# A change to a kernel

A Trainium2 kernel in raw Bass. Each change is traced through the code before it is run; then its result is given, and at the end why.

## The inputs

From the reference program:

~~~python
kernel_name = 'mk_decoder_preln_d2_seqx_r8_749c0c'
~~~

The reference program's inputs, by name, type and shape:

~~~text
x: float32 [4, 256, 256]
ctx_2048: float32 [4, 256, 256]
mask_BxS2_ik0: int32 [4, 256]
L0_attn_Wq: float32 [256, 32, 64]
L0_attn_bq: float32 [32, 64]
L0_attn_Wk: float32 [256, 8, 64]
L0_attn_bk: float32 [8, 64]
L0_attn_Wv: float32 [256, 8, 64]
L0_attn_bv: float32 [8, 64]
L0_attn_Wo: float32 [32, 64, 256]
L0_attn_bo: float32 [256]
L0_attn_sinks: float32 [32]
L0_xattn_Wq: float32 [256, 256]
L0_xattn_bq: float32 [256]
L0_xattn_Wk: float32 [256, 256]
L0_xattn_bk: float32 [256]
L0_xattn_Wv: float32 [256, 256]
L0_xattn_bv: float32 [256]
L0_xattn_Wo: float32 [256, 256]
L0_xattn_bo: float32 [256]
L0_xattn_ln_gamma: float32 [256]
L0_xattn_ln_beta: float32 [256]
L0_xattn_residual_scale: float32 []
L0_ffn_router_weight: float32 [8, 256]
L0_ffn_gate_up_proj: float32 [8, 352, 256]
L0_ffn_down_proj: float32 [8, 256, 176]
L0_ffn_sh_gate_w: float32 [704, 256]
L0_ffn_sh_up_w: float32 [704, 256]
L0_ffn_sh_down_w: float32 [256, 704]
L0_ffn_shared_gate_w: float32 [1, 256]
L1_attn_wq: float32 [2048, 256]
L1_attn_bq: float32 [2048]
L1_attn_wk: float32 [2048, 256]
L1_attn_bk: float32 [2048]
L1_attn_wv: float32 [2048, 256]
L1_attn_bv: float32 [2048]
L1_attn_wo: float32 [256, 2048]
L1_attn_bo: float32 [256]
L1_attn_ln_g: float32 [256]
L1_attn_ln_b: float32 [256]
L1_xattn_Wh: float32 [2, 128, 128]
L1_xattn_wg_w: float32 [256, 256]
L1_xattn_wo_w: float32 [256, 256]
L1_xattn_gn_gamma: float32 [256]
L1_xattn_gn_beta: float32 [256]
L1_ffn_W_q: float32 [256, 128]
L1_ffn_keys: float32 [2, 64, 64]
L1_ffn_down_embed: float32 [512, 256]
L1_ffn_up_embed: float32 [512, 256]
L1_ffn_gate_w: float32 [256, 1024]
L1_ffn_up_w: float32 [256, 1024]
L1_ffn_down_w: float32 [1024, 256]
~~~

## The kernel

This version passes the check below. Parts that the changes do not touch are left out, as marked.

~~~python
from contextlib import ExitStack
import numpy as np
import concourse.bass as bass
import concourse.mybir as mybir
from concourse.alu_op_type import AluOpType as ALU
F32 = mybir.dt.float32
F32R = mybir.dt.float32r
BF16 = mybir.dt.bfloat16
U32 = mybir.dt.uint32
ACT = mybir.ActivationFunctionType
AX = mybir.AxisListType
P = 128
B, S, D = 4, 256, 256
# ... lines 14 to 16 left out
NC = 512
NH2 = T // NC
LN_EPS = 1e-5
# ... lines 20 to 44 left out
class Kernel:
# ... lines 46 to 48 left out
        self.xn = self.sb(ctx, "xn", [P, NT, D])
# ... lines 50 to 58 left out
    def place(self, ctx, *groups, side=None):
        for group in groups:
            self.arrived[group] = self.nc.alloc_semaphore(name=group + "_arrived")
# ... lines 62 to 71 left out
    def sb(self, ctx, name, shape, dt=F32):
        return ctx.enter_context(self.nc.sbuf_tensor("sb_" + name, shape, dt))
    def ps(self, ctx, name, n=NC):
        return ctx.enter_context(self.nc.psum_tensor(name, [P, n], F32))
    def sem(self, name):
        s = self.nc.alloc_semaphore(name=name)
        self.sems.append(s)
        return s
# ... lines 80 to 96 left out
HALF = NT // 2
def row_stats(nc, dve, k, src, done, turn, half):
    tiles = range(half * HALF, (half + 1) * HALF)
    for t in tiles:
        nc.vector.bn_stats(k.stats[:, t, :], src[:, t, :]).then_inc(done, 1)
    dve.wait_ge(done, (turn * 2 + half) * 2 * HALF + HALF)
    for t in tiles:
        nc.vector.bn_aggr(k.mv[:, t, :], k.stats[:, t, :]).then_inc(done, 1)
def root_ready(turn, half):
    return 1 + 2 * (turn * 2 + half + 1)
def row_scale(nc, dve, k, src, dst, rstd_ready, turn, half, out_sem):
    dve.wait_ge(rstd_ready, root_ready(turn, half))
    for t in range(half * HALF, (half + 1) * HALF):
        nc.vector.tensor_scalar(dst[:, t, :], src[:, t, :], k.mv[:, t, 0:1], k.rstd[:, t:t + 1],
                                ALU.subtract, ALU.mult).then_inc(out_sem, 1)
def row_scale_by(nc, dve, k, src, by, plus, mid, dst, done, rstd_ready, turn, half, mid_sem, count, out_sem):
    tiles = range(half * HALF, (half + 1) * HALF)
    dve.wait_ge(done, (turn * 2 + half + 1) * 2 * HALF)
# ... lines 115 to 117 left out
    dve.wait_ge(rstd_ready, root_ready(turn, half))
# ... lines 119 to 122 left out
def norm_rows(nc, dve, k, src, dst, done, rstd_ready, turn, out_sem):
    for half in range(2):
        row_stats(nc, dve, k, src, done, turn, half)
    for half in range(2):
        row_scale(nc, dve, k, src, dst, rstd_ready, turn, half, out_sem)
def set_exponent(nc, k, rstd_ready):
    nc.gpsimd.memset(k.minus_half[:, :], -0.5).then_inc(rstd_ready, 1)
def inverse_root(nc, pool, k, done, rstd_ready, turn, eps=LN_EPS, halves=range(2)):
    for half in halves:
        cols = slice(half * HALF, (half + 1) * HALF)
        pool.wait_ge(done, (turn * 2 + half + 1) * 2 * HALF)
        nc.gpsimd.tensor_scalar(k.ve[:, cols], k.mv[:, cols, 1], eps, None, ALU.add).then_inc(rstd_ready, 1)
        pool.wait_ge(rstd_ready, root_ready(turn, half) - 1)
        nc.gpsimd.tensor_tensor(k.rstd[:, cols], k.ve[:, cols], k.minus_half[:, cols], ALU.pow).then_inc(rstd_ready, 1)
def turn_half(nc, pe, k, banks, xn_ready, base, turned, h):
    per = NC // P
    for t in range(per):
        pe.wait_ge(xn_ready, base + h * per + t + 1)
# ... lines 141 to 147 left out
def attention_0(nc, k, src):
    with ExitStack() as ctx:
# ... lines 150 to 155 left out
        both = parts("wo", [P, 2 * KD * D])
# ... lines 157 to 176 left out
        OT = [parts(f"OT{i}", [P, NC]) for i in range(2)]
        pS = [k.ps(ctx, f"a0_pS{i}") for i in range(A0_R)]
        pT, pO, pY, pp = (k.ps(ctx, "a0_" + n) for n in ("pT", "pO", "pY", "pp"))
        v_bank = [pT, pO]
        sem = lambda name: k.sem("a0_" + name)
        wk_in, wv_in, w_in, wo_in = sem("wk_in"), sem("wv_in"), [sem("w_in0"), sem("w_in1")], [sem("wo_in0"), sem("wo_in1")]
        first_kr, kr_in = [sem("first_kr0"), sem("first_kr1")], [sem("kr_in0"), sem("kr_in1")]
        ln, xn_ready, turned, xT_ready, x_high = sem("ln"), sem("xn_ready"), sem("turned"), sem("xT_ready"), sem("x_high")
        proj, roped, summed, k_summed = sem("proj"), sem("roped"), sem("summed"), sem("k_summed")
        valued, v_ready, ns_ready, column = sem("valued"), sem("v_ready"), sem("ns_ready"), sem("column")
        scored, maxed, probs, rec_ready, normed = (sem("scored"), sem("maxed"), sem("probs"), sem("rec_ready"),
                                                   sem("normed"))
        turnedP, PT_ready, weighed, OT_high, OT_ready = (sem("turnedP"), sem("PT_ready"), sem("weighed"), sem("OT_high"),
                                                         sem("OT_ready"))
        projected, added, bo_in, rstd_ready = sem("projected"), sem("added"), sem("bo_in"), sem("rstd_ready")
# ... lines 192 to 194 left out
        def halves(G):
# ... lines 196 to 250 left out
        def _(pool):
# ... lines 252 to 301 left out
            pool.wait_ge(xn_ready, NT)
# ... lines 303 to 320 left out
        def _(act):
            def w_to_high(G, par):
                act.wait_ge(w_in[par], halves(G))
# ... lines 324 to 326 left out
            def wo_to_high(G, par):
                act.wait_ge(wo_in[par], halves(G))
                if G < 2:
                    act.wait_ge(proj, FIRST + G * len(LATER))
                else:
                    act.wait_ge(projected, (G - 1) * NB)
# ... lines 333 to 336 left out
            for j in (0, 2, 1, 3):
                act.wait_ge(turned, (j % NH2) + 1)
                high_of(nc, part_of(k.xs[0], j), pS[j][:, :]).then_inc(x_high, 1)
            act.wait_ge(wv_in, 32)
            high_of(nc, wvs[0][:, :], wv).then_inc(wv_high, 1)
            def exps(G, b, h):
# ... lines 343 to 353 left out
                out.then_inc(probs, 1)
            def evac_PT(G, b, h):
# ... lines 356 to 358 left out
                nc.scalar.copy(PT[h], pT[:, :]).then_inc(PT_ready, 1)
            def high_OT(G, b):
                act.wait_ge(weighed, G * (2 * NB) + (2 * b + 2))
                if some(G, b, 2):
                    act.wait_ge(projected, G * NB + (b - 1))
                high_of(nc, OT[b % 2][0][:, :], pO[:, :]).then_inc(OT_high, 1)
# ... lines 365 to 394 left out
        def _(dve):
            dve.wait_ge(k.x_in, 16 * NT)
            norm_rows(nc, dve, k, k.x, k.xn, ln, rstd_ready, 0, xn_ready)
            for i, j in enumerate((0, 2, 1, 3)):
                dve.wait_ge(x_high, i + 1)
                low_of(nc, part_of(k.xs[1], j), pS[j][:, :], part_of(k.xs[0], j)).then_inc(xT_ready, 1)
# ... lines 401 to 416 left out
            def rope_queries(G, par, c):
# ... lines 418 to 422 left out
                rope(n, tq, w[par][:, A0_NQ + c % 2:A0_NQ + c % 2 + 1], c % 2 == 0, summed, half if half else None)
# ... lines 424 to 427 left out
            def sinks(G, par):
                dve.wait_ge(w_in[par], halves(G))
# ... lines 430 to 437 left out
            def maxima(G, par, b, h):
                if h == 0:
                    dve.wait_ge(scored, G * NB + (b + 1))
                if some(G, b, 1):
                    dve.wait_ge(probs, G * (A0_R * NB) + (A0_R * (b - 1) + h + 1))
# ... lines 443 to 446 left out
                for qt in range(2):
                    out = nc.vector.tensor_tensor_reduce(
                        nS[:, h, qt, 0:S], pS[h][:, qt * S:(qt + 1) * S], wmask[:, qt, :], -1.0,
                        nsink[par][:, h:h + 1], ALU.add, ALU.min, nm[b % 2][:, h, qt:qt + 1])
                out.then_inc(maxed, 1)
            def invert(G, b, p):
                dve.wait_ge(probs, G * (A0_R * NB) + (A0_R * b + 2 * p + 2))
# ... lines 454 to 457 left out
            def low_OT(G, b):
                dve.wait_ge(OT_high, G * NB + (b + 1))
                low_of(nc, OT[b % 2][1][:, :], pO[:, :], OT[b % 2][0][:, :]).then_inc(OT_ready, 1)
            def add_y(G, b):
                dve.wait_ge(projected, G * NB + (b + 1))
# ... lines 463 to 511 left out
        def _(pe):
            k.wait(pe, "ident")
            turn_rows(nc, pe, k, pS, xn_ready, 0, turned)
# ... lines 515 to 542 left out
            def scores(G, par, b):
                if G == 0 and b % 2 == 0:
                    pe.wait_ge(first_kr[b // 2], 16 * KEY_COPIES)
                if b == 0:
                    if G >= 1:
                        pe.wait_ge(kr_in[par], 16 * KEY_COPIES * ((G + 1) // 2))
                    pe.wait_ge(summed, sums_no(G, 0) + 1)
                if b == 2:
                    pe.wait_ge(summed, sums_no(G, 1) + 1)
                if some(G, b, 1):
                    pe.wait_ge(maxed, G * (A0_R * NB) + A0_R * b)
                for qt in range(2):
                    for e in range(2):
                        for h in range(A0_R):
                            strip = slice(32 * h, 32 * h + 32)
                            c = b * S + qt * P
                            out = nc.tensor.matmul(pS[h][:, qt * S:(qt + 1) * S], qT[par][e][strip, c:c + P],
# ... lines 560 to 573 left out
            def weigh(G, b, p):
                pe.wait_ge(PT_ready, G * (A0_R * NB) + (A0_R * b + 2 * p + 2))
                if p == 0 and some(G, b, 1):
                    pe.wait_ge(OT_ready, G * NB + b)
# ... lines 578 to 582 left out
            def project_out(G, par, b, qt):
                if qt == 0:
                    if b == 0:
                        pe.wait_ge(wo_split, G + 1)
                    pe.wait_ge(OT_ready, G * NB + (b + 1))
                    if some(G, b, 1):
                        pe.wait_ge(added, G * NB + b)
                for p in range(2):
                    out = split_product(nc, pY[:, qt * D:(qt + 1) * D],
                                        [g[:, p * S + qt * P:p * S + (qt + 1) * P] for g in OT[b % 2]],
                                        [g[:, p * D:(p + 1) * D] for g in wos[par]], start=(p == 0), stop=(p == 1))
                if qt == 1:
                    out.then_inc(projected, 1)
# ... lines 596 to 642 left out
                project_out(G, 1, NB - 2, qt)
            weigh(G, NB - 1, 1)
            for qt in range(2):
# ... lines 646 to 652 stand in the diff
    if begun:
        ln, rstd_ready, xn_ready = begun.ln, begun.rstd_ready, begun.xn_ready
    else:
        ln, rstd_ready, xn_ready = sem("ln"), sem("rstd_ready"), sem("xn_ready")
    def on_vector(dve):
        if begun:
            row_scale(nc, dve, k, k.x, k.xn, rstd_ready, 0, 1, xn_ready)
        else:
            norm_rows(nc, dve, k, k.x, k.xn, ln, rstd_ready, 0, xn_ready)
    def on_gpsimd(pool):
        if begun:
            inverse_root(nc, pool, k, ln, rstd_ready, 0, eps, halves=(1,))
        else:
            set_exponent(nc, k, rstd_ready)
            inverse_root(nc, pool, k, ln, rstd_ready, 0, eps)
    def on_tensor(pe):
        turn_rows(nc, pe, k, banks, xn_ready, 0, turned)
        if whole:
            pe.wait_ge(xT_ready, 4)
    high_ready, low_ready = (sem("high_ready"), sem("low_ready")) if split else (None, None)
    def part(tile, j):
        return tile[:, j // NH2, (j % NH2) * NC:(j % NH2 + 1) * NC]
    BY_HALF = (0, 2, 1, 3)
    def on_scalar(act):
        for j in BY_HALF:
            act.wait_ge(turned, (j % NH2) + 1)
            if whole:
                nc.scalar.copy(part(k.xT, j), banks[j][:, :]).then_inc(xT_ready, 1)
            if split:
                high_of(nc, part(k.xs[0], j), banks[j][:, :]).then_inc(high_ready, 1)
    def lows_on_vector(dve):
        for i, j in enumerate(BY_HALF):
            dve.wait_ge(high_ready, i + 1)
            low_of(nc, part(k.xs[1], j), part(k.xT, j) if whole else banks[j][:, :], part(k.xs[0], j))\
                .then_inc(low_ready, 1)
    if split:
        return on_vector, on_gpsimd, on_tensor, on_scalar, lows_on_vector, low_ready
    return on_vector, on_gpsimd, on_tensor, on_scalar, (ln, rstd_ready, xn_ready, xT_ready)
X0_H, X0_D = 16, 16
X0_SLOT = 32
X0_ROWS = P // X0_SLOT
X0_QUADS = X0_H // X0_ROWS
X0_PAIRS = B * X0_QUADS * 2
X0_RING = 8
X0_CLIP = 50.0
def cross_attention_0(nc, k, src):
    with ExitStack() as ctx:
# ... lines 700 to 711 left out
        v = sb("v", [P, NT, X0_H, X0_SLOT])
        PT = [sb(f"PT{i}", [P, 2, 2, S]) for i in range(X0_RING)]
        oT = [sb(f"oT{i}", [P, NC]) for i in range(2)]
        rec = sb("rec", [P, 2, X0_H])
        O = [sb(f"O{i}", [P, X0_H, X0_D]) for i in range(2)]
        OT = sb("OT", [P, 2, KD, P])
        delta = k.xn
        pS = [k.ps(ctx, f"x0_pS{i}", 2 * NC) for i in range(3)]
# ... lines 720 to 725 stand in the diff
        ones_set = sem("ones_set")
        consts, qbias_ready, keyed, k_out, valued, v_out = (sem("consts"), sem("qbias_ready"), sem("keyed"),
                                                            sem("k_out"), sem("valued"), sem("v_out"))
        proj, q_out = sem("proj"), sem("q_out")
        scored, probs, clipped, weighed = sem("scored"), sem("probs"), sem("clipped"), sem("weighed")
        oT_ready, turnedT, rec_ready, O_ready, turnedO, OT_ready = (sem("oT_ready"), sem("turnedT"), sem("rec_ready"),
                                                                    sem("O_ready"), sem("turnedO"), sem("OT_ready"))
        projected, shaped, scaled = sem("projected"), sem("shaped"), sem("scaled")
        stated, rooted, mid, summed = sem("stated"), sem("rooted"), sem("mid"), sem("summed")
# ... lines 735 to 737 left out
        def half_of(bank, i):
            return bank[:, i * S:(i + 1) * S]
        END = X0_PAIRS + 24
# ... lines 741 to 744 left out
        def _(pool):
# ... lines 746 to 748 left out
            pool.wait_ge(xn_ready, NT)
            for t in range(NT):
                nc.gpsimd.tensor_tensor(k.x[:, t, :], k.x[:, t, :], rows[:, 3, :], ALU.add).then_inc(shaped, 1)
            def root(b):
                tiles = slice(2 * b, 2 * b + 2)
                pool.wait_ge(stated, 4 * b + 4)
                nc.gpsimd.tensor_scalar(k.ve[:, tiles], k.mv[:, tiles, 1], LN_EPS, None, ALU.add).then_inc(rooted, 1)
# ... lines 756 to 763 stand in the diff
            for m in range(KD):
                for half in range(NH2):
                    act.wait_ge(keyed, 2 * m + half + 1)
                    nc.scalar.activation(kT[:, m, half * NC:(half + 1) * NC], front[2 * m + half], ACT.Identity,
                                         bias=cols[:, 2 + m:3 + m]).then_inc(k_out, 1)
            on_scalar(act)
            def queries_out(b):
# ... lines 771 to 775 left out
                for e in range(2):
                    for m in range(KD):
                        out = nc.scalar.activation(qz[b % 2][:, e, m, :], half_of(pc, m), ACT.Identity,
                                                   bias=qbias[:, e, m:m + 1], scale=hmask[:, e:e + 1])
                out.then_inc(q_out, 1)
            def exps(n):
# ... lines 782 to 784 left out
                nc.scalar.activation(PT[n % X0_RING][:, :, :, :].rearrange("p h c s -> p (h c s)"), pS[n % 3][:, :],
                                     ACT.Exp).then_inc(probs, 1)
            def evac_o(u):
                act.wait_ge(weighed, 2 * u + 2)
                if u >= 2:
                    act.wait_ge(turnedT, 2 * (u // 2))
                nc.scalar.copy(oT[u % 2][:, :], pO[:, :]).then_inc(oT_ready, 1)
            def evac_OT(b):
# ... lines 793 to 799 stand in the diff
                    exps(n)
                for b in range(B):
                    if n == 8 * b + 3 and b + 1 < B:
# ... lines 803 to 805 left out
                for u in range(2 * B):
# ... lines 807 to 809 left out
        def _(dve):
# ... lines 811 to 821 left out
            bv = rows[:, 0, :].rearrange("p (h n) -> p h n", h=X0_H)
            def values_out(b):
                dve.wait_ge(valued, b + 1)
                for kt in range(2):
                    bank = pO if b == 1 else pc
                    nc.vector.tensor_tensor(v[:, 2 * b + kt, :, 0:X0_D],
                                            half_of(bank, kt).rearrange("p (h n) -> p h n", h=X0_H),
                                            bv, ALU.add).then_inc(v_out, 1)
            def clip(n):
                b = quad(n // 2)[0]
                dve.wait_ge(probs, n + 1)
# ... lines 833 to 835 left out
                                                  bound[:, 2 * b + kt:2 * b + kt + 1], ALU.max, ALU.min)
                out.then_inc(clipped, 1)
# ... lines 838 to 844 stand in the diff
                    dve.wait_ge(turnedO, b)
                nc.vector.tensor_tensor(O[qt][:, :, :], o[:, :, 0:X0_D],
                                        rec[:, qt, :].rearrange("p (h o) -> p h o", o=1).to_broadcast([P, X0_H, X0_D]),
                                        ALU.mult).then_inc(O_ready, 1)
# ... lines 849 to 855 stand in the diff
                dve.wait_ge(scaled, b + 1)
                for t in (2 * b, 2 * b + 1):
                    nc.vector.bn_stats(k.stats[:, t, :], delta[:, t, :]).then_inc(stated, 1)
# ... lines 859 to 862 left out
                for t in (2 * b, 2 * b + 1):
                    nc.vector.scalar_tensor_tensor(out=delta[:, t, :], in0=delta[:, t, :], scalar=k.mv[:, t, 0:1],
                                                   in1=rows[:, 2, :], op0=ALU.subtract, op1=ALU.mult).then_inc(mid, 1)
            def add_normed(b):
# ... lines 867 to 869 left out
                for t in (2 * b, 2 * b + 1):
                    nc.vector.scalar_tensor_tensor(out=k.x[:, t, :], in0=delta[:, t, :], scalar=k.rstd[:, t:t + 1],
                                                   in1=k.x[:, t, :], op0=ALU.mult, op1=ALU.add).then_inc(summed, 1)
# ... lines 873 to 875 left out
            for n in range(END):
                if n < X0_PAIRS:
                    clip(n)
                for b in range(B):
# ... lines 880 to 882 left out
                        normalise(b, 0)
                    if n == 8 * b + 12:
# ... lines 885 to 893 stand in the diff
            k.wait(pe, "ctx")
            for m in range(KD):
                for half in range(NH2):
                    for d in range(KD):
                        out = nc.tensor.matmul(front[2 * m + half], w[:, 1, d, m * P:(m + 1) * P],
                                               cT[:, d, half * NC:(half + 1) * NC], start=(d == 0), stop=(d == KD - 1))
                    out.then_inc(keyed, 1)
            def project_values(b):
# ... lines 902 to 905 left out
                for kt in range(2):
                    for d in range(KD):
                        out = nc.tensor.matmul(half_of(pO if b == 1 else pc, kt),
# ... lines 909 to 915 left out
            def project_queries(b):
                if b == 0:
                    pe.wait_ge(v_out, 2)
                elif b == 1:
                    pe.wait_ge(q_out, 1)
                elif b == 2:
# ... lines 922 to 924 left out
                for m in range(KD):
                    for d in range(KD):
                        out = nc.tensor.matmul(half_of(pc, m), w[:, 0, d, m * P:(m + 1) * P],
                                               k.xT[:, d, b * S:(b + 1) * S], start=(d == 0), stop=(d == KD - 1))
                out.then_inc(proj, 1)
            def scores(Q):
# ... lines 931 to 933 left out
                if Q >= 1:
                    pe.wait_ge(probs, max(2 * Q - 1, 1))
                for kt in range(2):
                    for r in range(X0_ROWS):
                        strip = slice(r * X0_SLOT, (r + 1) * X0_SLOT)
                        at = (r % 2) * NC + kt * S
                        out = nc.tensor.matmul(pS[(2 * Q + r // 2) % 3][:, at:at + S],
# ... lines 941 to 944 left out
            def weigh(Q):
# ... lines 946 to 950 left out
                elif Q % X0_QUADS == 0:
# ... lines 952 to 961 left out
            def turn_oT(b, qt):
                if qt == 0:
# ... lines 964 to 992 stand in the diff
                if Q < X0_PAIRS // 2:
                    scores(Q)
                for b in range(B):
                    if Q == 4 * b + 6:
                        turn_oT(b, 0)
                if 0 <= Q - 2 < X0_PAIRS // 2:
                    weigh(Q - 2)
                for b in range(B):
                    if Q == 4 * b + 1 and b + 1 < B:
# ... lines 1002 to 1016 left out
def experts_0(nc, k, src):
    with ExitStack() as ctx:
# ... lines 1019 to 1041 left out
        pg = [k.ps(ctx, f"m0_pg{i}") for i in range(2)]
        pu = [k.ps(ctx, f"m0_pu{i}") for i in range(2)]
        acc = [k.ps(ctx, f"m0_acc{i}") for i in range(4)]
        table = nc.dram_tensor("m0_table", (M0_COLS, M0_PER, T), F32, kind="Internal").ap()
# ... lines 1046 to 1052 stand in the diff
        few_out, second_cw = sem("few_out"), sem("second_cw")
        logits, lg_ready, routed, gates, comb_ready = (sem("logits"), sem("lg_ready"), sem("routed"),
                                                       sem("gates"), sem("comb_ready"))
        turnedC, combT_ready, table_out = sem("turnedC"), sem("combT_ready"), sem("table_out")
# ... lines 1057 to 1061 left out
        LAST = M0_TILES - 1
        PAIRS = (M0_TILES - 3) // 2
        assert M0_TILES == 3 + 2 * PAIRS
        def tiles(eng, step):
# ... lines 1066 to 1070 left out
            step(LAST, LAST % 2)
        def early(n, count):
            return isinstance(n, int) and n < count
        def arrivals(n, par, ahead=1):
            return 16 * (n // 2 + 1 - ahead) if isinstance(n, int) else n * 8 + (16 - 16 * ahead - 8 * par)
        @block.sync
        def _(sp):
# ... lines 1078 to 1085 left out
            sp.dma_start(table, spread_rows).then_inc(table_out, 16)
            rows = table.rearrange("e g t -> (e g) t")
            def weights_of(n, par):
                sp.dma_start(cw[par][:, :], per_granule(rows, n)).then_inc(cw_in[par], 16)
            def step(n, par):
                sp.wait_ge(gu_split, n + 1)
# ... lines 1092 to 1097 stand in the diff
                    .then_inc(dn_in[par], 16)
# ... lines 1099 to 1105 stand in the diff
            step(LAST - 2, LAST % 2)
        @block.gpsimd
        def _(pool):
# ... lines 1109 to 1111 left out
        def _(act):
            def gate_up_high(n, par):
                if early(n, 2):
                    k.wait(act, "m0")
                else:
                    act.wait_ge(gu_in[par], arrivals(n, par))
                    act.wait_ge(gated, 2 * n - 2)
                high_of(nc, gus[par][0][:, :], gu[par][:, :]).then_inc(gu_high, 1)
            def down_high(n, par):
                if early(n, 2):
                    k.wait(act, "m0")
                else:
                    act.wait_ge(dn_in[par], arrivals(n, par))
                    act.wait_ge(down_done, n - 1)
# ... lines 1126 to 1138 stand in the diff
                    if not early(n, 1):
                        act.wait_ge(up_done, 2 * n + h - 1)
                    nc.scalar.activation(sg[h][:, :], pg[h][:, :], ACT.Silu).then_inc(silu_done, 1)
# ... lines 1142 to 1147 left out
        def _(dve):
            def gate_up_low(n, par):
                dve.wait_ge(gu_high, n + 1)
                low_of(nc, gus[par][1][:, :], gu[par][:, :], gus[par][0][:, :]).then_inc(gu_split, 1)
# ... lines 1152 to 1156 left out
                    dve.wait_ge(h_high, 2 * n + h + 1)
                    half = slice(h * NC, (h + 1) * NC)
                    low_of(nc, hs[par][1][:, half], hT[h][:, :], hs[par][0][:, half]).then_inc(h_split, 1)
# ... lines 1160 to 1165 stand in the diff
                .then_inc(lg_ready, 1)
            dve.wait_ge(lg_ready, 1)
            for t in range(NT):
# ... lines 1169 to 1198 left out
            def times_up(n, par):
                for h in range(2):
# ... lines 1201 to 1203 left out
                    nc.vector.tensor_tensor(hu[h][:, :], sg[h][:, :], pu[h][:, :], ALU.mult).then_inc(up_done, 1)
            def times_combine(n, par):
# ... lines 1206 to 1208 left out
                for h in range(2):
                    dve.wait_ge(up_done, 2 * n + h + 1)
                    if not early(n, 1):
                        dve.wait_ge(h_split, 2 * n + h - 1)
# ... lines 1213 to 1219 stand in the diff
                down_low(n, par)
                h_low(n, par)
            tiles(dve, step)
# ... lines 1223 to 1228 left out
        def _(pe):
            k.wait(pe, "m0")
# ... lines 1231 to 1236 left out
            def gate_up(n, par):
                pe.wait_ge(gu_split, n + 1)
                for h in range(2):
# ... lines 1240 to 1243 left out
                    for bank, off in ((pg[h], 0), (pu[h], D)):
# ... lines 1245 to 1274 left out
            gate_up(LAST, LAST % 2)
            down(LAST - 1, 1 - LAST % 2)
            down(LAST, LAST % 2, last=True)
def attention_1(nc, k, src):
    with ExitStack() as ctx:
# ... lines 1280 to 1306 left out
        OT = [parts(f"OT{i}", [P, 2 * P]) for i in range(2)]
        pp = [k.ps(ctx, f"a1_pp{i}") for i in range(2)]
        pS = [k.ps(ctx, f"a1_pS{i}") for i in range(2)]
# ... lines 1310 to 1312 left out
        turn_banks = [pS[0], pS[1], pT, pO[0]]
        sem = lambda name: k.sem("a1_" + name)
# ... lines 1315 to 1319 left out
        ln, rstd_ready, centred, xn_ready = sem("ln"), sem("rstd_ready"), sem("centred"), sem("xn_ready")
# ... lines 1321 to 1324 left out
        scored, maxed, probs, turnedP, PT_ready = (sem("scored"), sem("maxed"), sem("probs"),
                                                   sem("turnedP"), sem("PT_ready"))
        weighed, rec_ready = sem("weighed"), sem("rec_ready")
        OT_ready, projected, added = sem("OT_ready"), sem("projected"), sem("added")
# ... lines 1329 to 1344 left out
        def more(H, n):
            return not isinstance(H, int) or H + n < A1_H
        def before(H, c, n):
            return isinstance(H, int) and A1_U * H + c < n
        def w_arrived(eng, H, par):
            if isinstance(H, int):
# ... lines 1351 to 1354 left out
        def wo_arrived(eng, H, par):
            if not isinstance(H, int):
                eng.wait_ge(wo_in[par], H * 8 + 8 * par)
            elif H >= 1:
# ... lines 1359 to 1367 left out
        def _(sp):
            sp.dma_start(wo[1][:, :], src["a1_wo"][1]).then_inc(wo_in[1], 16)
            def of_head(tile, name, h):
                part = src[name][h] if isinstance(h, int) else src[name][bass.ds(h, 1)].rearrange("g p n -> p (g n)")
# ... lines 1372 to 1393 left out
        def _(pool):
            set_exponent(nc, k, rstd_ready)
            exponents = k.minus_half[:, :].rearrange("p (a n) -> p a n", a=2)
            for half in range(2):
                cols = slice(half * HALF, (half + 1) * HALF)
                pool.wait_ge(ln, (half + 1) * 2 * HALF)
                nc.gpsimd.tensor_scalar(spread2[:, 0, cols], k.mv[:, cols, 1], LN_EPS, None, ALU.add)
                nc.gpsimd.tensor_scalar(spread2[:, 1, cols], k.mv[:, cols, 1], 1.0 + LN_EPS, LN_EPS * LN_EPS,
                                        ALU.mult, ALU.add).then_inc(rstd_ready, 1)
                pool.wait_ge(rstd_ready, root_ready(0, half) - 1)
                nc.gpsimd.tensor_tensor(root2[:, :, cols], spread2[:, :, cols], exponents, ALU.pow).then_inc(rstd_ready, 1)
# ... lines 1405 to 1439 left out
        def _(act):
# ... lines 1441 to 1447 left out
            def wo_to_high(H, par):
                wo_arrived(act, H, par)
                if not (isinstance(H, int) and H < 2):
                    act.wait_ge(projected, (H - 1) * A1_U)
# ... lines 1452 to 1477 left out
            def step(H, par, first=False, last=False, drain=False):
                for b in range(A1_U if not drain else 1):
# ... lines 1480 to 1485 left out
                    if not drain:
# ... lines 1487 to 1491 left out
                        nc.scalar.activation(Pm[b % 2][:, P:3 * P], nS[b % 2][:, P:3 * P], ACT.Exp,
                                             bias=nm[b % 2][:, 1:2], scale=-1.0, accum_out=den[b][:, 1:2])\
                            .then_inc(probs, 1)
# ... lines 1495 to 1505 left out
                    if exists(H, b, 1, first, drain):
                        h, u, _ = after(H, b, 1)
                        act.wait_ge(weighed, h * A1_U + (u + 1))
                        high_of(nc, OT[u % 2][0][:, :], pO[u % 2][:, 0:2 * P]).then_inc(OT_high, 1)
# ... lines 1510 to 1515 left out
        def _(dve):
# ... lines 1517 to 1519 left out
            for half in range(2):
                dve.wait_ge(ln, (half + 1) * 2 * HALF)
# ... lines 1522 to 1524 left out
            for half in range(2):
                cols = slice(half * HALF, (half + 1) * HALF)
                dve.wait_ge(rstd_ready, root_ready(0, half))
                dve.wait_ge(centred, (half + 1) * HALF)
# ... lines 1529 to 1531 left out
                for t in range(half * HALF, (half + 1) * HALF):
                    nc.vector.scalar_tensor_tensor(out=k.xn[:, t, :], in0=k.xn[:, t, :], scalar=root2[:, 1, t:t + 1],
                                                   in1=rows[:, 1, :], op0=ALU.mult, op1=ALU.add).then_inc(xn_ready, 1)
# ... lines 1535 to 1546 left out
            def maxima(H, b):
                dve.wait_ge(scored, H * A1_U + (b + 1))
                if not before(H, b, 2):
                    dve.wait_ge(probs, H * A1_U + (b - 1))
                dve.sem_inc(gate, 1)
# ... lines 1552 to 1566 left out
            def invert(H, u):
                dve.wait_ge(probs, H * A1_U + (u + 1))
# ... lines 1569 to 1571 left out
            def add_y(H, u):
                dve.wait_ge(projected, H * A1_U + (u + 1))
# ... lines 1574 to 1581 left out
            def low_OT(H, u):
                dve.wait_ge(OT_high, H * A1_U + (u + 1))
                low_of(nc, OT[u % 2][1][:, :], pO[u % 2][:, 0:2 * P], OT[u % 2][0][:, :]).then_inc(OT_ready, 1)
# ... lines 1585 to 1615 left out
        def _(pe):
# ... lines 1617 to 1652 left out
            def turn_P(H, u):
                pe.wait_ge(probs, H * A1_U + (u + 1))
# ... lines 1655 to 1659 left out
            def weigh(H, par, u):
                pe.wait_ge(PT_ready, H * A1_U + (u + 1))
                pe.wait_ge(v_ready, H * 2 + (u + 1 - 2 * par))
                if not before(H, u, 2):
                    pe.wait_ge(OT_ready, H * A1_U + (u - 1))
# ... lines 1665 to 1669 left out
            def project_out(H, par, u):
                pe.wait_ge(OT_ready, H * A1_U + (u + 1))
# ... lines 1672 to 1678 left out
                out.then_inc(projected, 1)
# ... lines 1680 to 1704 left out
def retention_1(nc, k, src):
    with ExitStack() as ctx:
# ... lines 1707 to 1720 left out
        sem = lambda name: k.sem("x1_" + name)
        on_vector, on_gpsimd, on_tensor, on_scalar, (ln, rstd_ready, _, _) = \
            norm_and_turn(nc, k, ctx, "x1", bb)
        filled, moved, ones_set = sem("filled"), sem("moved"), sem("ones_set")
        scored, raw_ready, A_ready, weighed, O_ready = (sem("scored"), sem("raw_ready"), sem("A_ready"),
                                                        sem("weighed"), sem("O_ready"))
# ... lines 1727 to 1729 left out
        projected, added = sem("projected"), sem("added")
        following = k.norm_of_f1
# ... lines 1732 to 1735 left out
        def _(pool):
# ... lines 1737 to 1739 left out
            pool.sem_inc(following.rstd_ready, 1)
            inverse_root(nc, pool, k, following.ln, following.rstd_ready, 0, halves=(0,))
        @block.scalar
        def _(act):
# ... lines 1744 to 1765 left out
            for half in range(2):
                for h in range(X1_H):
                    act.wait_ge(weighed, X1_H * half + h + 1)
                    nc.scalar.copy(O[:, half * HALF:(half + 1) * HALF, h * P:(h + 1) * P],
                                   ba[X1_H * half + h][:, :].rearrange("p (t n) -> p t n", t=HALF)).then_inc(O_ready, 1)
            for g in (2, 3):
                move_gate(g)
            for j in (0, 2, 1, 3):
                act.wait_ge(turned, (j % NH2) + 1)
                nc.scalar.copy(k.xT[:, j // NH2, (j % NH2) * NC:(j % NH2 + 1) * NC], bb[j][:, :]).then_inc(mT_ready, 1)
        @block.vector
        def _(dve):
# ... lines 1778 to 1793 left out
            dve.wait_ge(shaped, 2 * HALF)
            dve.wait_ge(O_ready, 2)
# ... lines 1796 to 1798 left out
            dve.wait_ge(O_ready, 4)
# ... lines 1800 to 1803 left out
            for n, t in enumerate(range(HALF, NT)):
                dve.wait_ge(shifted, n + 1)
                nc.vector.tensor_tensor(k.xn[:, t, :], k.xn[:, t, :], W[:, t, :], ALU.mult).then_inc(mixed, 1)
            def add(g):
                dve.wait_ge(projected, g + 1)
# ... lines 1809 to 1820 left out
            dve.wait_ge(following.ln, 4 * HALF)
        @block.tensor
        def _(pe):
# ... lines 1824 to 1886 left out
            for g in range(4):
                if g % 2 == 0:
                    turn_half(nc, pe, k, bb, mixed, 0, turned, g // 2)
                    pe.wait_ge(mT_ready, g + 2)
                    pe.wait_ge(O_ready, 4)
# ... lines 1892 to 1896 left out
                out.then_inc(projected, 1)
F1_GT, F1_ET = 1024 // P, 512 // P
F1_KEYS, F1_TOP, F1_E, F1_R = 64, 8, 512, 64
def memory_1(nc, k, src, out_rows):
    with ExitStack() as ctx:
# ... lines 1902 to 1934 left out
        pg = [k.ps(ctx, f"f1_pg{i}") for i in range(2)]
        pu = [k.ps(ctx, f"f1_pu{i}") for i in range(2)]
        acc = [k.ps(ctx, f"f1_acc{i}") for i in range(4)]
        sem = lambda name: k.sem("f1_" + name)
# ... lines 1939 to 1944 left out
        kept, summed, stored = sem("kept"), sem("summed"), sem("stored")
# ... lines 1946 to 1996 left out
        def _(act):
# ... lines 1998 to 2016 left out
            for n in range(TILES):
# ... lines 2018 to 2024 left out
                for h in range(2):
# ... lines 2026 to 2029 left out
                    nc.scalar.activation(sg[h][:, :], pg[h][:, :], ACT.Silu).then_inc(silu_done, 1)
# ... lines 2031 to 2035 left out
        def _(dve):
# ... lines 2037 to 2045 left out
            def tile_of(n, between=lambda part: None):
                between(0)
                for h in range(2):
# ... lines 2049 to 2052 left out
                    nc.vector.tensor_tensor(hT[h][:, :], sg[h][:, :], pu[h][:, :], ALU.mult).then_inc(h_ready, 1)
# ... lines 2054 to 2171 left out
            for a in range(4):
                dve.wait_ge(summed, a + 1)
# ... lines 2174 to 2177 left out
        def _(pe):
# ... lines 2179 to 2188 left out
            def gate_up(n, halves=range(2)):
                pe.wait_ge(w_split, n + 1)
                for h in halves:
                    if n >= 1:
                        pe.wait_ge(h_ready, 2 * n + h - 1)
                    for bank, off in ((pg[h], 0), (pu[h], D)):
# ... lines 2195 to 2200 left out
                    if n >= F1_GT:
# ... lines 2202 to 2204 left out
                        for t in range(4):
                            out = nc.tensor.transpose(pu[h][:, t * P:(t + 1) * P],
                                                      PW[:, 4 * h + t, e * P:(e + 1) * P], k.tile["ident"][:, :])
                    out.then_inc(gated, 1)
            def down(n):
                for h in range(2):
# ... lines 2211 to 2213 left out
                    for t in range(h * NT // 2, (h + 1) * NT // 2):
# ... lines 2215 to 2218 left out
                        if n == TILES - 1 and t % 2 == 1:
                            out.then_inc(summed, 1)
# ... lines 2221 to 2239 left out
def program(nc, src, out):
    with ExitStack() as ctx:
        k = Kernel(nc, ctx)
        k.x_in = k.sem("x_in")
        first_layer = ctx.enter_context(ExitStack())
# ... lines 2245 to 2250 stand in the diff
        k.clear_semaphores()
        attention_1(nc, k, src)
        k.norm_of_f1 = BegunNorm(k, "f1")
        retention_1(nc, k, src)
        memory_1(nc, k, src, out)
def layouts(a):
# ... lines 2257 to 2268 left out
    out["a0_mask"] = np.where(far, MASKED, 0.0).astype(f).reshape(2, P, S).transpose(1, 0, 2).copy()
# ... lines 2270 to 2285 left out
    both = lambda v: np.broadcast_to(np.asarray(v), (P, v.shape[-1]))
# ... lines 2287 to 2296 left out
    out["x0_mask"] = a["mask_BxS2_ik0"].reshape(B, 2, P).transpose(2, 0, 1).reshape(P, NT)
# ... lines 2298 to 2344 left out
def kernel(**inputs):
# ... lines 2346 to 2349 left out
    src = {n: nc.dram_tensor(n, v.shape, mybir.dt.from_np(v.dtype), kind="ExternalInput").ap()
# ... lines 2351 to 2354 left out
    return got.results[0]["out"].reshape(B, S, D)
~~~

## The check

Each version is built for the chip and then run in the instruction-level simulator with its race detector on. The run must end, and the outputs must be finite and agree with the reference within bounds. A version can fail by a data race, a semaphore race, a deadlock, NaN or inf, wrong values, a read of memory that it has not written, or a refusal by the build. The simulator fills memory that was never written with NaN and refuses most reads of bytes that still belong to an earlier tile.

## Change 1, to the kernel above

~~~diff
--- before.py
+++ after.py
@@ -646,7 +646,8 @@
                 project_out(G, 1, NB - 1, qt)
 class BegunNorm:
     def __init__(self, k, tag):
-        self.ln, self.rstd_ready, self.xn_ready = (k.sem(f"{tag}_{name}") for name in ("ln", "rstd_ready", "xn_ready"))
+        sem = lambda name: k.nc.alloc_semaphore(name=f"{tag}_{name}")
+        self.ln, self.rstd_ready, self.xn_ready = sem("ln"), sem("rstd_ready"), sem("xn_ready")
 def norm_and_turn(nc, k, ctx, tag, banks, eps=LN_EPS, split=False, whole=True, begun=None):
     sem = lambda name: k.sem(f"{tag}_{name}")
     turned, xT_ready = sem("turned"), sem("xT_ready")
@@ -720,6 +721,14 @@
         pO = k.ps(ctx, "x0_pO")
         pc = k.ps(ctx, "x0_pc")
         front = [pS[i // 2][:, (i % 2) * NC:(i % 2 + 1) * NC] for i in range(4)]
+        following = k.norm_of_m0
+        LAST = B - 1
+        def bank_of_turned(b, qt):
+            return front[qt] if b == LAST else pc
+        def bank_of_O(b, qt):
+            return (front[2], pS[2][:, 0:NC])[qt] if b == LAST else pc
+        def bank_of_out(b, qt):
+            return half_of((front[3], pS[2][:, NC:2 * NC])[qt] if b == LAST else pc, qt)
         sem = lambda name: k.sem("x0_" + name)
         on_vector, on_gpsimd, on_tensor, on_scalar, (ln, rstd_ready, xn_ready, xT_ready) = \
             norm_and_turn(nc, k, ctx, "x0", front)
@@ -756,8 +765,11 @@
                 pool.wait_ge(rooted, 2 * b + 1)
                 nc.gpsimd.tensor_tensor(k.rstd[:, tiles], k.ve[:, tiles], k.minus_half[:, tiles], ALU.pow)\
                     .then_inc(rooted, 1)
+            pool.sem_inc(following.rstd_ready, 1)
             for b in range(B):
                 root(b)
+                if b == 1:
+                    inverse_root(nc, pool, k, following.ln, following.rstd_ready, 0, halves=(0,))
         @block.scalar
         def _(act):
             k.wait(act, "x0")
@@ -793,7 +805,12 @@
                 act.wait_ge(turnedO, b + 1)
                 if b >= 1:
                     act.wait_ge(projected, b)
-                nc.scalar.copy(OT[:, :, :, :].rearrange("p t c q -> p (t c q)"), pc[:, :]).then_inc(OT_ready, 1)
+                if b < LAST:
+                    nc.scalar.copy(OT[:, :, :, :].rearrange("p t c q -> p (t c q)"), pc[:, :]).then_inc(OT_ready, 1)
+                    return
+                for qt in range(2):
+                    act.wait_ge(turnedO, b + 1 + qt)
+                    nc.scalar.copy(OT[:, qt, :, :].rearrange("p c q -> p (c q)"), half_of(bank_of_O(b, qt), qt)).then_inc(OT_ready, 1)
             queries_out(0)
             for n in range(END):
                 if n < X0_PAIRS:
@@ -838,7 +855,7 @@
             def normalise(b, qt):
                 j = 2 * b + qt
                 dve.wait_ge(turnedT, j + 1)
-                o = pc[:, :].rearrange("p (h n) -> p h n", h=X0_H)
+                o = bank_of_turned(b, qt)[:, :].rearrange("p (h n) -> p h n", h=X0_H)
                 nc.vector.reciprocal(rec[:, qt, :], o[:, :, X0_D]).then_inc(rec_ready, 1)
                 dve.wait_ge(rec_ready, j + 1)
                 if b >= 1:
@@ -849,7 +866,9 @@
             def delta_stats(b):
                 dve.wait_ge(projected, b + 1)
                 for qt in range(2):
-                    out = nc.vector.scalar_tensor_tensor(out=delta[:, 2 * b + qt, :], in0=half_of(pc, qt),
+                    if b == LAST:
+                        dve.wait_ge(projected, b + 1 + qt)
+                    out = nc.vector.scalar_tensor_tensor(out=delta[:, 2 * b + qt, :], in0=bank_of_out(b, qt),
                                                          scalar=rs[:, 0:1], in1=scaled_bo[:, :],
                                                          op0=ALU.mult, op1=ALU.add)
                 out.then_inc(scaled, 1)
@@ -885,9 +904,16 @@
                         normalise(b, 1)
                     if n == 8 * b + 16:
                         delta_stats(b)
-                    if n == 8 * b + 18:
+                    if n == 8 * b + 18 and b != LAST - 1 or n == 8 * b + 21 and b == LAST - 1:
                         add_normed(b)
+                if n == 28:
+                    dve.wait_ge(summed, HALF)
+                    row_stats(nc, dve, k, k.x, following.ln, 0, 0)
+                if n == 31:
+                    row_scale(nc, dve, k, k.x, k.xn, following.rstd_ready, 0, 0, following.xn_ready)
             dve.wait_ge(summed, NT)
+            row_stats(nc, dve, k, k.x, following.ln, 0, 1)
+            dve.wait_ge(following.ln, 4 * HALF)
         @block.tensor
         def _(pe):
             k.wait(pe, "x0")
@@ -964,29 +990,39 @@
                     pe.wait_ge(oT_ready, 2 * b + 2)
                     if b <= 1:
                         pe.wait_ge(q_out, b + 3)
-                    else:
+                    elif b < LAST:
                         pe.wait_ge(scaled, b)
-                else:
+                    if b == LAST:
+                        pe.wait_ge(probs, X0_PAIRS)
+                elif b < LAST:
                     pe.wait_ge(O_ready, 2 * b + 1)
                 for q in range(X0_QUADS):
-                    out = nc.tensor.transpose(pc[:, q * P:(q + 1) * P],
+                    out = nc.tensor.transpose(bank_of_turned(b, qt)[:, q * P:(q + 1) * P],
                                               oT[q // 2][:, (q % 2) * S + qt * P:(q % 2) * S + (qt + 1) * P],
                                               k.tile["ident"][:, :])
                 out.then_inc(turnedT, 1)
             def turn_O(b):
-                pe.wait_ge(O_ready, 2 * b + 2)
+                pe.wait_ge(O_ready, 2 * b + (1 if b == LAST else 2))
                 for qt in range(2):
+                    if b == LAST and qt == 1:
+                        pe.wait_ge(O_ready, 2 * b + 2)
                     for c in range(KD):
-                        out = nc.tensor.transpose(pc[:, (2 * qt + c) * P:(2 * qt + c + 1) * P],
+                        out = nc.tensor.transpose(bank_of_O(b, qt)[:, (2 * qt + c) * P:(2 * qt + c + 1) * P],
                                                   O[qt][:, c * 8:(c + 1) * 8, :].rearrange("p h n -> p (h n)"),
                                                   k.tile["ident"][:, :])
+                    if b == LAST and qt == 0:
+                        out.then_inc(turnedO, 1)
                 out.then_inc(turnedO, 1)
             def project_out(b):
                 pe.wait_ge(OT_ready, b + 1)
                 for qt in range(2):
+                    if b == LAST and qt == 1:
+                        pe.wait_ge(OT_ready, b + 2)
                     for c in range(KD):
-                        out = nc.tensor.matmul(half_of(pc, qt), OT[:, qt, c, :], w[:, 3, c, :],
+                        out = nc.tensor.matmul(bank_of_out(b, qt), OT[:, qt, c, :], w[:, 3, c, :],
                                                start=(c == 0), stop=(c == KD - 1))
+                    if b == LAST and qt == 0:
+                        out.then_inc(projected, 1)
                 out.then_inc(projected, 1)
             project_queries(0)
             for Q in range(END // 2):
@@ -1046,7 +1082,7 @@
         few = nc.dram_tensor("m0_few", (M0_COLS, T), F32, kind="Internal").ap()
         sem = lambda name: k.sem("m0_" + name)
         on_vector, on_gpsimd, on_tensor, on_scalar, lows_on_vector, x_split = \
-            norm_and_turn(nc, k, ctx, "m0", [pg[0], pg[1], pu[0], pu[1]], split=True)
+            norm_and_turn(nc, k, ctx, "m0", [pg[0], pg[1], pu[0], pu[1]], split=True, begun=k.norm_of_m0)
         zero_set = sem("zero_set")
         gu_in, dn_in = [sem(f"gu_in{i}") for i in range(2)], [sem(f"dn_in{i}") for i in range(2)]
         cw_in = [sem(f"cw_in{i}") for i in range(2)]
@@ -1092,6 +1128,7 @@
                 sp.dma_start(gu[par][:, :], src["m0_gu"][bass.ds(n + 2, 1)].rearrange("g p n -> p (g n)"))\
                     .then_inc(gu_in[par], 16)
                 sp.wait_ge(h_ready, 2 * n + 2)
+                sp.wait_ge(table_out, 16)
                 weights_of(n + 2, par)
                 sp.wait_ge(dn_split, n + 1)
                 sp.dma_start(dn[par][:, :], src["m0_dn"][bass.ds(n + 2, 1)].rearrange("g p n -> p (g n)"))\
@@ -1099,7 +1136,6 @@
             def per_granule(rows, n):
                 g = rows[bass.ds(n * (P // M0_GRAN), P // M0_GRAN)]
                 return g.rearrange("(g o) t -> g o t", o=1).to_broadcast([P // M0_GRAN, M0_GRAN, T])
-            sp.wait_ge(table_out, 16)
             with sp.Fori(0, PAIRS) as i:
                 for s in range(2):
                     step(i * 2 + s, s)
@@ -1126,13 +1162,14 @@
                 high_of(nc, dns[par][0][:, :], dn[par][:, :]).then_inc(dn_high, 1)
             gate_up_high(0, 0)
             on_scalar(act)
+            gate_up_high(1, 1)
             act.wait_ge(gates, 1)
             nc.scalar.activation(eg[:, :, :], gap[:, :, :], ACT.Exp).then_inc(gates, 1)
             for h in range(2):
                 act.wait_ge(turnedC, 1)
                 nc.scalar.copy(combT[:, h * NC:(h + 1) * NC], acc[1 + h][0:M0_COLS, :]).then_inc(combT_ready, 1)
             def step(n, par):
-                if not (isinstance(n, int) and n == LAST):
+                if not (isinstance(n, int) and n in (0, LAST)):
                     gate_up_high(n + 1, 1 - par)
                 for h in range(2):
                     act.wait_ge(gated, 2 * n + h + 1)
@@ -1160,6 +1197,7 @@
             on_vector(dve)
             gate_up_low(0, 0)
             lows_on_vector(dve)
+            gate_up_low(1, 1)
             k.wait(dve, "m0")
             dve.wait_ge(logits, 1)
             nc.vector.tensor_copy(lg[:, :, :], acc[0][:, 0:NT * (M0_E + 1)].rearrange("p (t e) -> p t e", t=NT))\
@@ -1213,7 +1251,7 @@
                     nc.vector.tensor_tensor(hT[h][:, :], hu[h][:, :], cw[par][:, h * NC:(h + 1) * NC],
                                             ALU.mult).then_inc(h_ready, 1)
             def step(n, par):
-                if not (isinstance(n, int) and n == LAST):
+                if not (isinstance(n, int) and n in (0, LAST)):
                     gate_up_low(n + 1, 1 - par)
                 times_up(n, par)
                 times_combine(n, par)
@@ -2245,6 +2283,7 @@
         k.place(first_layer, "a0", "x0", "m0", side="right")
         attention_0(nc, k, src)
         k.place(ctx, "a1", "x1", "f1")
+        k.norm_of_m0 = BegunNorm(k, "m0")
         cross_attention_0(nc, k, src)
         experts_0(nc, k, src)
         first_layer.close()
~~~

### Trace

1. The hunks, in order.
   - `BegunNorm`: its three semaphores come from `nc.alloc_semaphore`, not `k.sem`.
   - Cross attention, setup: helpers put batch 3 on `pS` halves instead of `pc`.
   - Pool: `sem_inc` on `following.rstd_ready`, and `inverse_root` half 0 after `root(1)`.
   - ACT: `evac_OT(3)` split into two copies.
   - DVE: `normalise` and `delta_stats` use the new banks; `add_normed(2)` moves from n=34 to 37; `row_stats` at 28, `row_scale` at 31, and half-1 stats at the end.
   - PE: `turn_oT`, `turn_O` and `project_out` get different waits and increments for b=3.
   - Experts: `begun=k.norm_of_m0`; the `table_out` wait moves into `step`; `gate_up_high(1,1)` and `gate_up_low(1,1)` are hoisted.
   - `program`: creates `norm_of_m0`.

2. Semaphore allocation. The new m0 semaphores are not appended to `k.sems`, so `clear_semaphores` does not touch them. Their names are `m0_ln`, `m0_rstd_ready` and `m0_xn_ready`. With `begun` set, `norm_and_turn` takes them from `begun` and makes no second set. They are used only before the clear. The f1 set is created after the printed clear. No value is reused. The total number of semaphores cannot be formed from the printed lines; growth is a few at most.

3. Counts of the early norm, HALF=4.
   - `row_stats(...,0,0)`: four `bn_stats` bring `ln` to 4, the wait is for 4, and four `bn_aggr` bring it to 8. Pool waits for (0+0+1)*8 = 8.
   - `rstd_ready` goes 1 by `sem_inc`, 2 by the add (wait `root_ready(0,0)-1` = 2), 3 by the pow. `row_scale` waits for 3.
   - Half 1: `ln` wait is 8+4 = 12, then 16. In experts `inverse_root(..., halves=(1,))` waits for 16, `rstd_ready` goes 4, 5, and `row_scale` waits for 5.
   - `xn_ready` reaches 4 in cross attention and 8 in experts, as `turn_half` counts it from base 0.

   All agree. `k.minus_half` is no longer set in experts. Cross attention calls `norm_and_turn` without `begun`, so `set_exponent` writes it there, and its own `inverse_root` waits past that memset on the same queue.

4. Does the early norm overwrite live data? `delta = k.xn`, so `row_scale` at n=31 writes delta tiles 0..3.
   - Their last readers are `add_normed(0)` at n=18 and `add_normed(1)` at n=26. The line `dve.wait_ge(summed, HALF)` at n=28 waits until those four completed (two increments per batch, and `add_normed(2)` comes only at 37).
   - `k.mv` tiles 0..3 had the reader `root(b)` on Pool, which precedes the `rooted` increments that the normed rows depend on, plus the DVE centring, which feeds the same rows.
   - `k.rstd[:, 0:4]` is rewritten by Pool only after `ln` reaches 8, hence after the same `summed` wait. `k.ve` is Pool's own, behind the same wait.
   - `k.x` tiles 0..3 are read by `bn_stats` after their writes completed.

   The final half starts after `dve.wait_ge(summed, NT)`, covering tiles 4..7 in the same way.

5. Could Pool's new place between `root(1)` and `root(2)` deadlock? Pool waits for `ln` 8, which DVE supplies at n=28. DVE gets there needing only roots 0 and 1. At n=31 DVE needs `rstd_ready` 3, which needs only `ln` 8. `root(2)` needs `stated` 12, supplied by `delta_stats(2)` at n=32, and its result is first needed at n=37. The chain runs forward with no cycle. Moving `add_normed(2)` to 37 leaves it before `delta_stats(3)` at 40, which touches tiles 6 and 7 only.

6. Bank map for b=3. Each `pS[i]` is 2*NC fp32, two banks. Turned: pS[0] low and high. O: pS[1] low and pS[2] low. Out: pS[1] high and pS[2] high. These are six distinct banks, so an evacuation of one half never shares a bank with the PE's next write. The Trainium skill's PSUM page makes two engines on one bank and quadrant a collision, and the map avoids that.

   Who last used these banks? `exps(n)` on ACT reads `pS[n % 3]` for n up to 31. `turn_oT(3,0)` adds `pe.wait_ge(probs, X0_PAIRS)`, that is 32, so every exp has completed. It runs at Q=18, and `scores` stops at Q=15, so no score is written afterwards. PE's later writes follow that wait.

7. Removed waits. For b=3 `scaled, b` is dropped and so is `O_ready, 2*b+1` in `turn_oT(3,1)`. Both guarded `pc`; batch 3 does not write `pc`, and qt=1 goes to a different bank from qt=0. Other buffers: `oT` is covered by `oT_ready` 8; `O` by `dve.wait_ge(turnedO, b)` = 3 in `normalise`; `OT` by `act.wait_ge(projected, b)` = 3.

8. Run of b=3 with numbers.
   - `normalise(3,0)` waits `turnedT` 7, `normalise(3,1)` 8.
   - `turn_O(3)` waits `O_ready` 7, writes columns 0:256 of pS[1] low, and `turnedO` becomes 4. It waits `O_ready` 8, writes columns 256:512 of pS[2] low, and `turnedO` becomes 5.
   - ACT waits 4 then 5 and reads `half_of(...,0)` = 0:256 and `half_of(...,1)` = 256:512, both matching. The copy to `OT[:, qt]` is KD*P = 256 wide, equal to the source. `OT_ready` becomes 4, 5.
   - `project_out(3)` waits 4 and 5; `projected` becomes 4, 5.
   - `delta_stats(3)` waits 4 and 5 and reads the same `half_of` slices.

   Nothing earlier waits on these counters above its own batch, so the additional increments disturb no one. PE reading `OT` qt=0 while ACT writes qt=1 touches different bytes. The operands remain DVE, ACT and PE on PSUM; Pool gets none.

9. Experts, `table_out`. The old wait stood just before the `Fori`. Now it stands before `weights_of(n + 2, par)`, the step's only printed read of `table`. The constant 16 stays met on later trips. The `gu` DMA that now goes ahead waits `gu_split, n + 1`, so `gu[par]` has been read by both high and low.

10. Experts, hoist. ACT increments `gu_high` for tile 0, then 1, then `step(1)` makes tile 2; `step(0)` is skipped by `n in (0, LAST)`. DVE mirrors it and waits `gu_high` 2. `gate_up_high(1,1)` is early, so it waits on arrival of m0. DVE reaches `gate_up_low(1,1)` after `lows_on_vector`, which needs ACT's `on_scalar`, itself before `gate_up_high(1,1)` on ACT. There is no cycle. The skip requires trip 0 to be a Python int; the body of `tiles` is partly left out, but `early(n, 1)` needs the same form. The allocation of `gus` is left out; by its printed name tile 1 is first written here.

11. Weighing. No count, bank or buffer trace ended in a failure. The riskiest new access is batch 3's write into the `pS` banks while exps might still read them; `pe.wait_ge(probs, X0_PAIRS)` closes it. Next is the `row_scale` write into `k.xn` as delta, closed by `dve.wait_ge(summed, HALF)`. The forecast is a pass, with residual doubt over the left-out lines.

Verdict before the run: it passes the check (chance of passing: 86 in 100).

### Result

The version passed the check. It also gave the right result on a Trainium2 chip.

## Why change 1 passed

A near version failed with a data race:

~~~text
PsumBankConflict: PSUM bank conflict (core 0): PE WRITE(x0_pS1) and the earlier Activation READ(x0_pS1) both use PSUM bank 2, partitions 0-31, and nothing orders them: the earlier instruction is Activation instruction #506 and engine PE is only synchronized with Activation instructions through #505.
Prior Instruction I-5546 : ACT TensorCopy wait:S[x0_turnedO]>=4 out=[dt.float32@sb_x0_OT_set:[[512, 128], [1, 256]]] in=[dt.float32@x0_pS1_set:[[1024, 128], [1, 256]]]  update:S[x0_OT_ready]++1
[cut]
~~~

From that version to this one:

~~~diff
--- before.py
+++ after.py
@@ -726,8 +726,8 @@
         def bank_of_turned(b, qt):
             return front[qt] if b == LAST else pc
-        def bank_of_O(b):
-            return front[2] if b == LAST else pc
+        def bank_of_O(b, qt):
+            return (front[2], pS[2][:, 0:NC])[qt] if b == LAST else pc
         def bank_of_out(b, qt):
-            return half_of(front[3] if b == LAST else pc, qt)
+            return half_of((front[3], pS[2][:, NC:2 * NC])[qt] if b == LAST else pc, qt)
         sem = lambda name: k.sem("x0_" + name)
         on_vector, on_gpsimd, on_tensor, on_scalar, (ln, rstd_ready, xn_ready, xT_ready) = \
@@ -811,5 +811,5 @@
                 for qt in range(2):
                     act.wait_ge(turnedO, b + 1 + qt)
-                    nc.scalar.copy(OT[:, qt, :, :].rearrange("p c q -> p (c q)"), half_of(bank_of_O(b), qt)).then_inc(OT_ready, 1)
+                    nc.scalar.copy(OT[:, qt, :, :].rearrange("p c q -> p (c q)"), half_of(bank_of_O(b, qt), qt)).then_inc(OT_ready, 1)
             queries_out(0)
             for n in range(END):
@@ -1008,5 +1008,5 @@
                         pe.wait_ge(O_ready, 2 * b + 2)
                     for c in range(KD):
-                        out = nc.tensor.transpose(bank_of_O(b)[:, (2 * qt + c) * P:(2 * qt + c + 1) * P],
+                        out = nc.tensor.transpose(bank_of_O(b, qt)[:, (2 * qt + c) * P:(2 * qt + c + 1) * P],
                                                   O[qt][:, c * 8:(c + 1) * 8, :].rearrange("p h n -> p (h n)"),
                                                   k.tile["ident"][:, :])
~~~

The tightest place is batch 3's split evacuation of turned O. PE raises `turnedO` to 4 after the first half, then waits only `pe.wait_ge(O_ready, 2 * b + 2)`, a DVE count of 8, before transposing the second half. ACT, meanwhile, passes `act.wait_ge(turnedO, b + 1 + qt)` at 4 and copies the first half. Nothing orders those two. They are safe because `return (front[2], pS[2][:, 0:NC])[qt] if b == LAST else pc` puts the halves in separate banks.

The near version returned `front[2]` for both. `front[2]` is the low half of `pS[1]`. Its message names an ACT TensorCopy waiting for `x0_turnedO` >= 4, reading 256 columns of `x0_pS1` into `x0_OT`, against a PE write in bank 2. The writer's instruction is not printed, but it must be a qt=1 transpose: once `turnedO` is 4, no other PE write in cross attention goes to `front[2]`, since the output products go to `front[3]`. Columns 0:256 and 256:512 are disjoint, yet the bank is shared.

The deciding rule, from the message and the Trainium skill's PSUM page, is that two engines conflict by bank and quadrant, not by address. `bank_of_out` was split the same way: its qt=1 product would otherwise share `front[3]` with DVE's qt=0 read (alone, not run). For older ACT reads of these banks, `pe.wait_ge(probs, X0_PAIRS)` holds PE until all 32 exps are done.

The trace in hindsight. The forecast was right. Step 6 decided it: its six-bank map keeps each half's evacuation away from the PE's next write, which is what the near version lacked. Step 8 recounts correctly: `O_ready` 7 and 8, `turnedO` 4 and 5, `OT_ready` and `projected` 4 and 5. Step 11 ranked the exps' `probs` wait as riskiest, but the near run broke at the split O bank. One sentence of step 7 is too wide: `project_queries` writes `half_of(pc, m)` for every batch, so "batch 3 does not write `pc`" is true only of its turned, O and out tiles, which are the writes the dropped waits guarded. Step 2 rests on left-out lines for the semaphore total, and step 10 for the body of `tiles` and the allocation of `gus`; the pass in the simulator and on the chip settles these for this program.

To carry over. When an evacuation is split so that one engine reads the first half while PE writes the second, map each half to its PSUM bank. Disjoint columns in one bank and quadrant still conflict unless a wait orders the two.
